# A change to a kernel

A Trainium2 kernel in raw Bass. Each change is traced through the code before it is run; then its result is given, and at the end why.

## The inputs

From the reference program:

~~~python
kernel_name = 'mk_hybrid_d2_jaxref_r8_728a81'
~~~

The reference program's inputs, by name, type and shape:

~~~text
L0_attn_a_x: float32 [2, 1024, 128]
L0_attn_a_W_qkv: float32 [128, 384]
L0_attn_a_b_qkv: float32 [384]
L0_attn_a_A_qkv: float32 [128, 8]
L0_attn_a_B_qkv: float32 [8, 384]
L0_attn_a_W_proj: float32 [128, 128]
L0_attn_a_b_proj: float32 [128]
L0_attn_a_A_proj: float32 [128, 8]
L0_attn_a_B_proj: float32 [8, 128]
L0_attn_b_w_attn: float32 [384, 128]
L0_attn_b_b_attn: float32 [384]
L0_attn_b_w_proj: float32 [128, 128]
L0_attn_b_b_proj: float32 [128]
L0_ffn_W_r: float32 [128, 128]
L0_ffn_W_k: float32 [128, 128]
L0_ffn_W_v: float32 [128, 128]
L0_ffn_mu_r: float32 [128]
L0_ffn_mu_k: float32 [128]
L1_attn_a_W_in: float32 [192, 128]
L1_attn_a_W_gate: float32 [192, 128]
L1_attn_a_conv_w: float32 [192, 1, 4]
L1_attn_a_conv_b: float32 [192]
L1_attn_a_W_out: float32 [128, 192]
L1_attn_a_rg_in_w: float32 [192, 192]
L1_attn_a_rg_in_b: float32 [192]
L1_attn_a_rg_gate_w: float32 [192, 192]
L1_attn_a_rg_gate_b: float32 [192]
L1_attn_a_forget_lambda: float32 [192]
L1_attn_a_mlp_gate_w: float32 [192, 128]
L1_attn_a_mlp_up_w: float32 [192, 128]
L1_attn_a_mlp_down_w: float32 [128, 192]
L1_attn_a_norm1_w: float32 [128]
L1_attn_a_norm2_w: float32 [128]
L1_attn_b_Wq: float32 [128, 128]
L1_attn_b_bq: float32 [128]
L1_attn_b_Wk: float32 [128, 128]
L1_attn_b_bk: float32 [128]
L1_attn_b_Wv: float32 [128, 128]
L1_attn_b_bv: float32 [128]
L1_attn_b_Wo: float32 [128, 128]
L1_attn_b_bo: float32 [128]
L1_ffn_Wqkv: float32 [6, 128, 3072]
L1_ffn_q_scale: float32 [6, 64]
L1_ffn_k_scale: float32 [6, 64]
L1_ffn_Wo: float32 [6, 1024, 128]
L1_ffn_ln_g: float32 [6, 128]
L1_ffn_ln_b: float32 [6, 128]
L1_ffn_W1: float32 [6, 128, 682]
L1_ffn_b1: float32 [6, 682]
L1_ffn_W2: float32 [6, 341, 128]
L1_ffn_b2: float32 [6, 128]
~~~

## The kernel

This version passes the check below. Parts that the changes do not touch are left out, as marked.

~~~python
from contextlib import ExitStack, contextmanager
import numpy as np
import concourse.bass as bass
from concourse import mybir
F32, F32R, BF16 = mybir.dt.float32, mybir.dt.float32r, mybir.dt.bfloat16
ACT = mybir.ActivationFunctionType
ALU = mybir.AluOpType
AX = mybir.AxisListType
B, N, C = 2, 1024, 128
TILES = B * N // 128
BT = N // 128
PAD = 32
XW = PAD + N + 32
# ... lines 14 to 19 left out
QC = 96
CHUNKS = -(-N // QC)
QW = CHUNKS * QC
DEPTH = 6
INNER = 341
KB = 80
HID = 192
def shape_constants():
    i = np.arange(128)
    out = {"c_ident": np.eye(128, dtype=np.float32)}
    j, q = i[:, None], np.arange(QC)[None, :]
# ... lines 31 to 33 left out
    for h in range(2):
        for e, unit, ok in [(6 * h + c, 6 * h + c, band) for c in range(6)] + [(12 + h, 6 * h, first)]:
            E[0:QC, e, :] = np.where(ok, 0.0, NEG).T
            E[96 + unit, e, :] = 1.0
    out["c_E"] = E.reshape(128, -1)
    blocks = np.zeros((128, 7, KB), np.float32)
    i48, j80 = np.arange(48)[:, None], np.arange(KB)[None, :]
# ... lines 41 to 44 left out
    out["c_blocks"] = blocks.reshape(128, -1)
# ... lines 46 to 73 left out
def build(nc, I, out):
# ... lines 75 to 101 left out
    PS = ctx.enter_context(nc.psum_tensor("PS", [128, 8, 512], F32))
# ... lines 103 to 105 left out
        at = size = 0
    arena = XT = wbuf = causal_kq = causal_qk = None
    def cut(n, at=None):
# ... lines 109 to 115 left out
    ident_b = sb("ident_b", [128, 128], BF16)
# ... lines 117 to 149 left out
    def setup():
        st = cut(3000, 0)
        with stage("loaded", "made") as (block, loaded, made):
            @block.sync
            def _(sp):
                sp.dma_start(x_tok[:, :, :], I["L0_attn_a_x"].rearrange("b (t p) c -> p (b t) c", p=128)).then_inc(loaded, 16)
                sp.dma_start(ident[:, :], I["c_ident"]).then_inc(loaded, 16)
                sp.dma_start(st[:, 0:128], I["c_causal_kq"]).then_inc(loaded, 16)
                sp.dma_start(st[:, 896:1024], I["c_causal_qk"]).then_inc(loaded, 16)
# ... lines 159 to 166 left out
            def _(dve):
                dve.wait_ge(loaded, 4 * 16)
                nc.vector.tensor_copy(ident_b[:, :], ident[:, :])
# ... lines 170 to 220 left out
    def channel_mix():
        w_r, w_k, w_v = (wbuf[:, 128 * n:128 * n + 128] for n in range(3))
        mu = wbuf[:, 384:388]
        layernorm_to_xt([(w_r, I["t_W_r"]), (w_k, I["t_W_k"]), (w_v, I["t_W_v"]),
                         (mu[:, 0:1], I["L0_ffn_mu_r"].rearrange("(p o) -> p o", o=1)),
                         (mu[:, 1:2], I["L0_ffn_mu_k"].rearrange("(p o) -> p o", o=1))])
# ... lines 227 to 290 left out
    def attend(kind, room):
# ... lines 292 to 302 left out
        nothing = cut(64).bitcast(BF16)
# ... lines 304 to 314 left out
        def row(name, lo, n):
            return I[name][lo:lo + n].rearrange("(o n) -> o n", o=1).broadcast_to([128, n])
        def column(n, name, lo):
            return b_cols[:, n:n + 1], I[name][lo:lo + 128].rearrange("(p o) -> p o", o=1)
        loads = [(signs, I["c_signs"]), (select, I["c_select"])]
        if lora:
            loads += [(w_qkv, I["L0_attn_a_W_qkv"]), (w_p, I["L0_attn_a_W_proj"]),
                      (a_qkv_t, I["t_A_qkv"]), (b_qkv, I["L0_attn_a_B_qkv"]), (a_p_t, I["t_A_proj"]), (b_p_lora, I["L0_attn_a_B_proj"])]
            loads += [column(0, "L0_attn_a_b_qkv", 0), column(1, "L0_attn_a_b_qkv", 128)]
            loads += [(b_v, row("L0_attn_a_b_qkv", 256, 128)), (b_p, row("L0_attn_a_b_proj", 0, 128))]
        elif causal:
            loads += [(w_qkv, I["t_w_attn"]), (w_p, I["t_w_proj"])]
            loads += [column(0, "L0_attn_b_b_attn", 0), column(1, "L0_attn_b_b_attn", 128)]
            loads += [(b_v, row("L0_attn_b_b_attn", 256, 128)), (b_p, row("L0_attn_b_b_proj", 0, 128))]
        else:
            loads += [(wbuf[:, 0:128], I["t_Wq"]), (wbuf[:, 128:256], I["t_Wk"]), (wbuf[:, 256:384], I["t_Wv"]), (w_p, I["t_Wo"])]
# ... lines 331 to 355 left out
        def late(t, slot):
            names = []
            if slot == 0:
                names += [("piece", g, f) for g in range(1, HGROUPS) for f in range(4) if piece_step(g, f) == t]
                names += [("rows", half) for half in range(2 * HGROUPS) if found_in(half) + 1 == t]
            else:
                names += [("V", k) for k, at in enumerate((-3, -2, 2 * STEPS + 4, 2 * STEPS + 8)) if at == t]
# ... lines 363 to 372 left out
        with stage("delta", "weights", "spread_made", "grouped", "b_spread", "biases", "full", "free4", "free5", "free7", "made_first", "made", "preset", "vb_ready",
# ... lines 374 to 388 left out
            def _(sp):
                for half in range(2 * HGROUPS):
                    i, hf = half // 2, half % 2
                    taken(sp, "rows", half)
# ... lines 393 to 396 left out
            def _(pool):
# ... lines 398 to 406 left out
                def own_values(i):
                    taken(pool, "V", 2 * (i // 4) + 1)
# ... lines 409 to 426 left out
            def _(pe):
# ... lines 428 to 435 left out
                def maximum(g, couple, h):
# ... lines 437 to 443 left out
                    r = slice(32 * (2 * m + h), 32 * (2 * m + h) + 32)
                    last = nc.tensor.matmul(bank[:, 0:keys], q[r, 128 * qt:128 * qt + 128], k[r, 512 * kh:512 * kh + keys],
                                            start=True, stop=not masked, tile_position=(32 * (2 * m + h), 0), skip_group_check=True)
                    if not masked:
                        last.then_inc(full, 1)
                def mask_maximum(g, couple):
                    qt, kh, m = couple
                    if causal and kh == qt // 4:
                        for h in range(2):
                            bank, keys = PS[:, RING[number["max", g, couple, h] % 3], :], keys_of(qt, kh)
                            nc.tensor.matmul(bank[:, keys - 128:keys], ident_b[:, :], causal_qk[:, :], start=False, stop=True,
                                             skip_group_check=True).then_inc(full, 1)
                def scores(u):
# ... lines 457 to 463 left out
                    for h in range(2):
                        at = 32 * (2 * (u % 2) + h)
                        last = nc.tensor.matmul(PS[:, 2 * (u % 2) + h, first_q:512], k[at:at + 32, 128 * kt:128 * kt + 128],
                                                q[at:at + 32, 512 * hf + first_q:512 * hf + 512],
                                                start=True, stop=not masked, tile_position=(at, 0), skip_group_check=True)
                    if not masked:
                        last.then_inc(st_full, 1)
                def mask_scores(u):
                    hf, kt = steps[u // 2 % STEPS]
                    if causal and kt >= 4 * hf:
                        first_q = first_query(hf, kt)
                        for h in range(2):
                            last = nc.tensor.matmul(PS[:, 2 * (u % 2) + h, first_q:first_q + 128], ident_b[:, :], causal_kq[:, :], start=False, stop=True,
                                                    skip_group_check=True)
                        last.then_inc(st_full, 1)
                def values(t, part):
# ... lines 480 to 487 left out
                    if causal and kt > 0:
                        nc.tensor.matmul(PS[:, 6, :].rearrange("p (a n) -> p a n", a=4), nothing, nothing.unsqueeze(1).broadcast_to([128, 4, 128]),
                                         start=False, stop=False, skip_group_check=True)
                    if lo < hi:
                        for hh in range(4):
                            last = nc.tensor.matmul(PS[32 * hh:32 * hh + 32, 6, lo:hi], VB[i % 2][:, kt, hh, :],
                                                    PT[(2 * t + hh // 2) % 6][:, 512 * (hh % 2) + lo:512 * (hh % 2) + hi],
                                                    start=kt == 0 and part == 0, stop=t == last_step(2 * i + hf), tile_position=(0, 32 * hh),
                                                    skip_group_check=True)
                    if part == 1:
                        last.then_inc(pv_done, 1)
                def fills(t, slot):
                    for name in late(t, slot):
# ... lines 501 to 503 left out
                        if name[0] == "rows":
                            pe.wait_ge(m_ready, name[1] + 1)
                            last = nc.tensor.matmul(bank_for(*name)[0:16, 0:128], neg_max[name[1] % 2], ident_b[:, :], start=True, stop=True)
                        elif name[0] == "V":
# ... lines 508 to 543 left out
            def _(act):
# ... lines 545 to 557 left out
                def rows(half):
                    bank, bank_free = filled(act, "rows", half)
# ... lines 560 to 575 left out
                for t in range(START, ALL + 3):
# ... lines 577 to 581 left out
                    for name in late(t, 0):
                        if name[0] == "rows":
                            rows(name[1])
# ... lines 585 to 589 left out
            def _(dve):
# ... lines 591 to 618 left out
                def negate(half, last):
                    hf = half % 2
                    taken(dve, "max", half // 2, last, 1)
                    if half >= 2:
                        dve.wait_ge(full, number["rows", half - 2] + 1)
                    nc.vector.tensor_reduce(neg_max[half % 2].rearrange("p (h q) -> p h q", h=4).unsqueeze(3), maxima[:, :, 4 * hf:4 * hf + 4, :],
                                            AX.X, ALU.max, negate=True).then_inc(m_ready, 1)
                def values_in(k):
                    bank, bank_free = filled(dve, "V", k)
# ... lines 628 to 640 left out
                for t in range(START, ALL + 3):
                    for slot, (g, couple) in enumerate(couples_at(t)):
# ... lines 643 to 647 left out
                        for name in late(t, slot):
                            if name[0] == "V":
# ... lines 650 to 682 left out
    def rg_lru():
# ... lines 684 to 689 left out
        at = [0]
# ... lines 691 to 703 left out
        for dst, name in ((w_in, "t_W_in"), (w_gate, "t_W_gate"), (w_mg, "t_mlp_gate"), (w_mu, "t_mlp_up")):
            loads.append((dst, I[name]))
        for dst, name in ((w_ig, "t_rg_in"), (w_rg, "t_rg_gate"), (w_out, "t_W_out"), (w_md, "t_mlp_down")):
            for m, p, n, lo in PLACES:
                loads.append((dst[m][p:p + n, :], I[name][lo:lo + n, :]))
        for m, p, n, lo in PLACES:
            loads.append((vec[m][p:p + n, 0:4], I["conv_w"][lo:lo + n, :]))
            for c, name in enumerate(("L1_attn_a_conv_b", "L1_attn_a_rg_in_b", "L1_attn_a_rg_gate_b", "L1_attn_a_forget_lambda")):
                loads.append((vec[m][p:p + n, 4 + c:5 + c], I[name][lo:lo + n].rearrange("(p o) -> p o", o=1)))
        for m, name in enumerate(("L1_attn_a_norm1_w", "L1_attn_a_norm2_w")):
            loads.append((norms[:, m:m + 1], I[name].rearrange("(p o) -> p o", o=1)))
# ... lines 715 to 733 left out
        with stage(*names) as (block, full, free0, free1, free2, free3, free4, free5, free6, free7, padded, alink, dlink, sp_y, sq1, rs1, h_ready,
# ... lines 735 to 750 left out
            def _(pe):
# ... lines 752 to 756 left out
                def warm(bank, times):
                    for _ in range(times):
                        nc.tensor.matmul(bank.rearrange("p (a n) -> p a n", a=4), ident_b[:, :], ident_b[:, :].unsqueeze(1).broadcast_to([128, 4, 128]),
# ... lines 760 to 762 left out
                def expand_tail(name, weights, src, j):
                    bank = bank_for(name, j)
                    for b in range(2):
                        last = nc.tensor.matmul(bank[64 * b:64 * b + 64, :], weights[:, 128:192], q(src, 2 * b + j), start=True, stop=True,
                                                tile_position=(0, 64 * b), skip_group_check=True)
                    last.then_inc(full, 1)
                def contract(name, weights, src, j, lo, n):
                    banks = [bank_for(name, 2 * b + j) for b in range(2)]
                    for b in range(2):
                        nc.tensor.matmul(banks[b], weights[0][:, lo:lo + n], q(src[0], 2 * b + j), start=True, stop=False)
                    for b in range(2):
                        r = slice(64 * b, 64 * b + 64)
                        nc.tensor.matmul(banks[b], weights[1][r, lo:lo + n], q(src[1], j)[r, :], start=False, stop=True,
                                         tile_position=(64 * b, 0)).then_inc(full, 1)
                def contract_tail(name, weights, src, j):
                    bank = bank_for(name, j)
                    for b in range(2):
                        nc.tensor.matmul(bank[64 * b:64 * b + 64, :], weights[0][:, 128:192], q(src[0], 2 * b + j), start=True, stop=False,
                                         tile_position=(0, 64 * b), skip_group_check=True)
                    for b in range(2):
                        r = slice(64 * b, 64 * b + 64)
                        last = nc.tensor.matmul(bank[r, :], weights[1][r, 128:192], q(src[1], j)[r, :], start=False, stop=True,
                                                tile_position=(64 * b, 64 * b), skip_group_check=True)
# ... lines 786 to 822 left out
                for n, k in enumerate(MAINS):
                    b, j = k // 2, k % 2
                    r = slice(64 * b, 64 * b + 64)
                    bank = bank_for("y", k)
                    for t in range(4):
                        nc.tensor.matmul(bank[:, 128 * t:128 * t + 128], q(x2, k)[:, 128 * t:128 * t + 128], ident[:, :], start=t == 0, stop=False,
                                         skip_group_check=True)
                    pe.wait_ge(e_mu, n + 1)
                    for t in range(4):
                        nc.tensor.matmul(bank[:, 128 * t:128 * t + 128], q(act_up[0], k)[:, 128 * t:128 * t + 128], w_md[0], start=False, stop=False,
                                         skip_group_check=True)
                    pe.wait_ge(e_mu, 5 + j)
                    for t in range(4):
                        last = nc.tensor.matmul(bank[:, 128 * t:128 * t + 128], q(act_up[1], j)[r, 128 * t:128 * t + 128], w_md[1][r, :],
                                                start=False, stop=True, tile_position=(64 * b, 0), skip_group_check=True)
                    last.then_inc(full, 1)
            @block.scalar
            def _(act):
# ... lines 841 to 863 left out
                def sigmoid(name, dst, bias, main, done):
                    for k in MAINS if main else range(2):
# ... lines 866 to 868 left out
                        act.sem_inc(done, 1)
# ... lines 870 to 894 left out
            def _(dve):
# ... lines 896 to 946 left out
                for k in MAINS:
# ... lines 948 to 950 left out
                    dve.sem_inc(e_mix, 1)
# ... lines 952 to 954 left out
                def gate_up(name, dst, k):
# ... lines 956 to 960 left out
                    dve.sem_inc(e_mu, 1)
# ... lines 962 to 969 left out
    def window_layers(last):
        room = ExitStack()
        Room.uses += 1
        def own(name, shape, dt=F32):
            return room.enter_context(nc.sbuf_tensor(f"{name}_{Room.uses}", shape, dt))
        x_parts = [[own(f"x_{name}{b}", [128, XW], F32R) for name in ("high", "low")] for b in range(B)]
        w_qk, w_v, w_o = own("w_qk", [128, 256]), own("w_v", [128, 2, 128]), [own(f"w_o{m}", [128, C]) for m in range(2)]
        wqk_parts = [own(f"w_qk_{name}", [128, 256], F32R) for name in ("high", "low")]
        wv_parts = [own(f"w_v_{name}", [128, 256], F32R) for name in ("high", "low")]
        raw, rot = own("raw", [128, BT, 256]), own("rot", [128, BT, 256])
        cross = [own(f"cross{m}", [128, 1024]) for m in range(2)]
        squares = own("squares", [128, 1024])
        kT = [own(f"kT{m}", [128, XW]) for m in range(2)]
        qT = [own(f"qT{m}", [128, QW]) for m in range(2)]
        kT_b = [own(f"kT_b{m}", [128, XW], BF16) for m in range(2)]
        qT_b = [own(f"qT_b{m}", [128, QW], BF16) for m in range(2)]
        V = [own(f"V{m}", [128, CHUNKS, 256]) for m in range(2)]
        oT = [own(f"oT{m}", [128, QW]) for m in range(2)]
        PT = [own(f"PT{m}", [128, 2, 4 * QC]) for m in range(2)]
        log_den = own("log_den", [128, 4 * QC])
        rec_den = [own(f"rec_den{m}", [128, 4 * QC]) for m in range(2)]
        base_a, base_b, tab_a, tab_b = (own(name, [128, BT, 128]) for name in ("base_a", "base_b", "tab_a", "tab_b"))
        scales, swapped = own("scales", [128, 128]), own("swapped", [128, 128])
        xs, staged = own("xs", [128, 2, BT, C // 2]), own("staged", [128, BT, C // 2])
        n_parts = [own(f"n_{name}", [128, N], F32R) for name in ("high", "low")]
        gated = [own(f"gated{n}", [128, N]) for n in range(3)]
        w1, w2 = own("w1", [128, 2 * INNER]), own("w2", [128, 3, C])
        w1_parts = [own(f"w1_{name}", [128, 2 * INNER], F32R) for name in ("high", "low")]
        ff_cols, b2_row = own("ff_cols", [128, 8]), own("b2_row", [128, C])
# ... lines 999 to 1005 stand in the diff
        st_E, st_mask = (V[m][:, :, :].rearrange("p c n -> p (c n)")[:, 0:n] for m, n in ((0, 14 * 128), (1, 7 * KB)))
        normed_tok = gated[0][:, :].rearrange("p (t c) -> p t c", t=BT)
        nT = gated[1]
        def shifted_columns(part, f):
            lo = PAD + 512 * f
            return part[0:64, lo:lo + 512], part[64:128, lo + 1:lo + 513 - f]
        GROUPS = (range(0, 5), range(5, 11))
        STEPS = (range(0, 4), range(4, 8), range(8, 11))
        NS = len(STEPS)
        def present(l, b, p):
            if isinstance(l, int) and l == DEPTH:
                return False, p == 0, p <= 1, p == 1, 1 <= p <= 6
            start = isinstance(l, int) and b == 0
            late = not (start and p < 2)
            return True, not (start and p == 0), late, late and p % 2 == 1, not start
        def late_names(l, b, p, slot):
            a, bb, oo, yy, ff = present(l, b, p)
            names = []
            if yy:
                names += {0: ["Y0"], 1: ["Y1"]}.get(slot, [])
            if a:
                values_of = {0: {0: [0], 5: [1], 1: [2, 3], 3: [4, 5]}, 7: {}}.get(p, {5: [0], 3: [1]} if p % 2 else {0: [2], 5: [3], 1: [4], 3: [5]})
                names += [f"V{f}" for f in values_of.get(slot, ())] + {2: ["K0", "q0"], 4: ["K1", "q1"]}.get(slot, [])
            if ff:
# ... lines 1030 to 1045 left out
        def fill(l, b, p, name):
            if isinstance(l, int):
                return IN_FIRST[b, p, name] if l == 0 else N0 + K * (DEPTH - 1) + IN_TAIL[b, p, name]
            return l * K + (N0 - K + IN_LAYER[b, p, name])
        def before(l, b, p, name):
            if isinstance(l, int):
                return fill(l, b, p, name) // 4
            return l * (K // 4) + (N0 - K + IN_LAYER[b, p, name]) // 4
        def bank_of(l, b, p, name):
            if isinstance(l, int):
                return fill(l, b, p, name) % 4
            return (N0 + IN_LAYER[b, p, name]) % 4
        def need(eng, s, value):
            if not (isinstance(value, int) and value <= 0):
# ... lines 1060 to 1075 left out
        with stage("full", "free0", "free1", "free2", "free3", "max_turned", "rows_made", "wqk_in", "wqk_split", "wv_in", "wv_split", "wo_in", "scales_in", "tab_a_made", "tab_b_made",
                   "st_full", "exp_done", "pv_full", "ln_done", "den_done", "o_done",
                   "raw_in", "sq_done", "red_done", "bounded", "ln2_done", "rn_ready", "cross_done", "add_done", "rot_done", "cast_done",
                   "ff_in", "w1_split", "staged_in", "xs_in", "b2_added", "stat", "lnv", "rs", "normed", "nl_done", "xh_in", "passed",
                   "bases_in", "loaded", "zeroed", "consts_made", "set_stat", "set_lnv", "set_rs", "set_normed", "set_turned", "set_high", "set_low", "summed", "stored") as (
# ... lines 1081 to 1083 left out
                ff_in, w1_split, staged_in, xs_in, b2_added, stat, lnv, rs, normed, nl_done, xh_in, passed,
                bases_in, loaded, zeroed, consts_made, set_stat, set_lnv, set_rs, set_normed, set_turned, set_high, set_low, summed, stored):
# ... lines 1086 to 1092 left out
            def need_apart(eng, s, value):
                need(eng, s, value)
                if not isinstance(value, int):
                    eng.sem_inc(passed, 1)
# ... lines 1097 to 1099 left out
            def _(sp):
                def qk_weights(layer, p):
                    sp.dma_start(w_qk[:, :], I["w_pairs"][bass.ds(layer * PAIRS + p, 1), :, 0:256].rearrange("o p n -> (o p) n")).then_inc(wqk_in, 16)
                def v_weights(layer, j):
                    sp.dma_start(w_v[:, :, :], I["w_pairs"][bass.ds(layer * PAIRS + 2 * j, 2), :, 256:384].rearrange("o p n -> p o n")).then_inc(wv_in, 16)
                def scale_rows(layer):
                    for n, name in enumerate(("L1_ffn_q_scale", "L1_ffn_k_scale")):
                        src = I[name][bass.ds(layer, 1), :]
                        for dst, lo, at in ((scales, 0, 64 * n), (scales, 32, 64 * n + 32), (swapped, 32, 64 * n), (swapped, 0, 64 * n + 32)):
                            sp.dma_start(dst[:, at:at + 32], src[:, lo:lo + 32].broadcast_to([128, 32])).then_inc(scales_in, 16)
                def ff_weights(layer):
                    sp.dma_start(w1[:, :], I["L1_ffn_W1"][bass.ds(layer, 1), :, :].rearrange("o p n -> (o p) n")).then_inc(ff_in, 16)
                    for n, (lo, width) in enumerate(FF):
                        sp.dma_start(w2[0:width, n, :], I["L1_ffn_W2"][bass.ds(layer, 1), lo:lo + width, :].rearrange("o p n -> (o p) n")).then_inc(ff_in, 16)
                    sp.dma_start(ff_cols[:, :], I["ff_cols"][bass.ds(layer, 1), :, :].rearrange("o p n -> (o p) n")).then_inc(ff_in, 16)
                    sp.dma_start(b2_row[:, :], I["L1_ffn_b2"][bass.ds(layer, 1), :].broadcast_to([128, C])).then_inc(ff_in, 16)
                def position(l, b, p):
                    a, bb, oo, yy, ff = present(l, b, p)
                    it = item(l, b, p)
                    following = l if b == 0 or not a else (l + 1) % DEPTH if isinstance(l, int) else sp.snap((l + 1) % DEPTH)
# ... lines 1120 to 1123 left out
                    if a and p % 2 == 1:
                        if yy:
                            need_apart(sp, full, fill(l, b, p, "Y1") + 1)
                        for m in range(2):
                            src = I["w_out_pairs"][bass.ds(l * PAIRS + (p - 1 + m), 1), :, :]
# ... lines 1129 to 1133 left out
                        sp.dma_start(xs[0:1, 1, 1:BT, :], staged[127:128, 0:BT - 1, :]).then_inc(xs_in, 16)
                    if a:
                        if b == 1 and p == 1:
                            need(sp, tab_a_made, l + 1)
                            need(sp, tab_b_made, l + 1)
                            scale_rows(following)
                        need_apart(sp, wqk_split, it * 2 + 4)
                        if p < 6:
                            qk_weights(l, p + 2)
                        else:
                            qk_weights(following, p - 6)
                        if p % 2 == 0:
                            j = p // 2
                            need(sp, wv_split, ff_index(l, b) * 8 + (8 + 2 * j + 4))
                            if j < 2:
                                v_weights(l, j + 2)
                            else:
                                v_weights(following, j - 2)
                qk_weights(0, 0)
                sp.dma_start(base_a[:, :, :], I["c_rot_a"].rearrange("p (t n) -> p t n", t=BT)).then_inc(bases_in, 16)
                sp.dma_start(base_b[:, :, :], I["c_rot_b"].rearrange("p (t n) -> p t n", t=BT)).then_inc(bases_in, 16)
                v_weights(0, 0)
                scale_rows(0)
                sp.dma_start(st_E, I["c_E"]).then_inc(loaded, 16)
                sp.dma_start(st_mask, I["c_blocks"]).then_inc(loaded, 16)
                sp.wait_ge(wqk_split, 2)
                qk_weights(0, 1)
                sp.wait_ge(wv_split, 2)
                v_weights(0, 1)
                ff_weights(0)
                layers(sp, position, lambda: None)
                if last:
                    for b in range(B):
                        sp.wait_ge(summed, 1 if b == 0 else 3)
                        sp.dma_start(out[b, :, :].rearrange("(t p) c -> p t c", p=128), x_tok[:, BT * b:BT * b + BT, :]).then_inc(stored, 16)
                    sp.wait_ge(stored, 32)
            @block.tensor
            def _(pe):
                def bank_for(l, b, p, name):
                    need(pe, free[bank_of(l, b, p, name)], before(l, b, p, name))
                    return PS[:, bank_of(l, b, p, name), :]
                def maximum(l, b, p, g):
# ... lines 1176 to 1183 stand in the diff
                                at = QC * c + 48 * u
                                last = nc.tensor.matmul(banks[h][64 * u:64 * u + 48, KB * i:KB * i + KB], qT_b[par][64 * h:64 * h + 64, at:at + 48],
                                                        kT_b[par][64 * h:64 * h + 64, at:at + KB], start=False, stop=True,
                                                        tile_position=(64 * h, 64 * u), skip_group_check=True)
                    last.then_inc(full, 2)
                def scores(l, b, p, r, s):
                    chunks = STEPS[s]
                    par = (p + 1) % 2
                    if s == 0:
                        need(pe, rows_made, r + 1)
                    need(pe, exp_done, r * NS + s)
                    for i, c in enumerate(chunks):
                        g = int(c in GROUPS[1])
                        for h in range(2):
                            e = 12 + h if c == 0 else 6 * h + c - GROUPS[g][0]
# ... lines 1199 to 1208 stand in the diff
                        pe.wait_ge(set_normed, 4 * k + 4)
                        for t in range(4 * k, 4 * k + 4):
                            last = nc.tensor.transpose(PS[:, 4 + k, 128 * (t % 4):128 * (t % 4) + 128], x_run[:, t, :], ident[:, :])
                        last.then_inc(set_turned, 1)
                def second_batch():
                    turn_in(1)
                    pe.wait_ge(zeroed, ZEROED)
                    pe.wait_ge(consts_made, 4)
                def values(r, s, pair):
                    chunks = STEPS[s]
                    need(pe, exp_done, r * NS + (s + 1))
                    need(pe, o_done, r * NS + s)
                    for i, c in enumerate(chunks):
                        for h in range(2):
                            at = 128 * (pair % 2) + 64 * h
                            nc.tensor.matmul(PS[64 * h:64 * h + 64, 6, QC * i:QC * i + QC], V[pair // 2 % 2][:, c, at:at + 64],
                                             PT[s % 2][:, h, QC * i:QC * i + QC], start=True, stop=True, tile_position=(0, 64 * h))
                    for h in range(2):
                        last = nc.tensor.matmul(PS[64 * h:64 * h + 64, 7, 0:QC * len(chunks)], ones[:, 0:64], PT[s % 2][:, h, 0:QC * len(chunks)],
                                                start=True, stop=True, tile_position=(0, 64 * h))
                    last.then_inc(pv_full, 1)
                def query_keys(l, b, p, i):
                    if i == 0:
                        if isinstance(l, int) and l == 0 and p == 0:
                            pe.wait_ge(set_low, 4 * b + 4)
                        need(pe, wqk_split, item(l, b, p) * 2 + 2)
                        if p == 0 and not isinstance(l, int):
                            if b == 0:
                                taken(pe, l - 1, 1, 7, "X1")
                            else:
                                taken(pe, l, 0, 7, "X1")
                    bank = bank_for(l, b, p, f"Q{i}")
                    for j in range(2):
                        t = 2 * i + j
                        for n, (m, w) in enumerate(PRODUCTS):
                            last = nc.tensor.matmul(bank[:, 256 * j:256 * j + 256], x_parts[b][m][:, PAD + 128 * t:PAD + 128 * t + 128], wqk_parts[w][:, :],
                                                    start=n == 0, stop=n == 2)
                    last.then_inc(full, 1)
                def max_rows(l, b, p):
                    need(pe, exp_done, (item(l, b, p) - 1) * NS)
# ... lines 1249 to 1257 stand in the diff
                        need(pe, o_done, (item(l, b, p) - 1) * NS)
                        need(pe, wo_in, (item(l, b, p) - 1) * 16)
                    bank = bank_for(l, b, p, f"Y{f}")
                    for j in range(4):
                        t = 4 * f + j
                        for m in range(2):
                            last = nc.tensor.matmul(bank[:, 128 * j:128 * j + 128], oT[m][:, 128 * t:128 * t + 128], w_o[m][:, :], start=m == 0, stop=m == 1)
                    last.then_inc(full, 1)
                def keep_warm(n):
                    for _ in range(n):
                        nc.tensor.matmul(PS[:, 4, 0:480], ident_b[:, :], block_mask[:, 0:6, :], start=True, stop=True)
                def late(l, b, p, slot):
                    it, phi = item(l, b, p), ff_index(l, b)
                    for name in late_names(l, b, p, slot):
                        kind, f = name[0], int(name[1])
                        if kind == "Y":
                            outputs(l, b, p, f)
                        elif kind == "V":
                            j = (p + 1) // 2
                            if f == 0:
                                need(pe, wv_split, phi * 8 + (8 + 2 * j + 2))
                            bank = bank_for(l, b, p, name)
                            for c in range(2 * f, min(2 * f + 2, CHUNKS)):
                                for n, (m, w) in enumerate(PRODUCTS):
                                    last = nc.tensor.matmul(bank[:, 256 * (c % 2):256 * (c % 2) + 256], x_parts[b][m][:, QC * c:QC * c + 128], wv_parts[w][:, :],
                                                            start=n == 0, stop=n == 2)
                            last.then_inc(full, 1)
                        elif kind in "Kq":
                            need(pe, rot_done, it * 2 + (f + 1))
                            bank = bank_for(l, b, p, name)
                            lo = 0 if kind == "q" else 128
                            for j in range(4):
                                last = nc.tensor.transpose(bank[:, 128 * j:128 * j + 128], rot[:, 4 * f + j, lo:lo + 128], ident[:, :])
                            last.then_inc(full, 1)
                        elif kind == "N":
                            if f == 0 and isinstance(l, int) and l == DEPTH:
# ... lines 1294 to 1299 left out
                        elif kind in "GA":
# ... lines 1301 to 1303 left out
                            if kind == "G" and f == 0 and isinstance(l, int) and l == DEPTH:
# ... lines 1305 to 1331 left out
                def position(l, b, p):
# ... lines 1333 to 1352 left out
                    for s in range(NS - 1):
                        if bb:
                            scores(l, b, p, r, s + 1)
                            if isinstance(l, int) and l == 0 and (b, p) == (0, 1) and s == 0:
# ... lines 1357 to 1363 left out
            def _(act):
                load_ln_exp()
                def bring_in(b):
                    tiles = slice(BT * b, BT * b + BT)
# ... lines 1368 to 1397 left out
                def rows_in(r):
                    need(act, max_turned, r + 1)
                    nc.scalar.copy(R[96:128, :, :], PS[96:128, 4, 0:2 * QC].rearrange("p (g n) -> p g n", g=2)).then_inc(rows_made, 1)
                def exps(r, s):
                    n = QC * len(STEPS[s])
# ... lines 1403 to 1405 left out
                def denominators(r, s):
                    n = QC * len(STEPS[s])
                    need(act, pv_full, r * NS + (s + 1))
                    nc.scalar.activation(log_den[:, 0:n], PS[:, 7, 0:n], ACT.Ln).then_inc(ln_done, 1)
                    need(act, ln_done, r * NS + (s + 1))
                    need(act, o_done, r * NS + (s - 1))
                    nc.scalar.activation(rec_den[s % 2][:, 0:n], log_den[:, 0:n], ACT.Exp, scale=-1.0).then_inc(den_done, 1)
                def late(l, b, p, slot):
                    phi = ff_index(l, b)
                    if slot == 4 and p == 2 and present(l, b, p)[4]:
                        need(act, stat, phi * 16 + 16)
                        nc.scalar.activation(rstd[:, 0:BT], moments[:, 0:BT, 1], ACT.Ln, bias=eps_ap).then_inc(lnv, 1)
                        need(act, lnv, phi + 1)
                        nc.scalar.activation(rstd[:, 0:BT], rstd[:, 0:BT], ACT.Exp, scale=-0.5).then_inc(rs, 1)
                    for name in late_names(l, b, p, slot):
                        kind, f = name[0], int(name[1])
                        if kind in "AYZ":
                            continue
                        if kind == "N" and f == 0:
                            need(act, ff_in, (l + b) * 96)
                        bank, bank_free = filled(act, l, b, p, name)
                        if kind == "V":
                            if isinstance(l, int) and l == 0 and (b, p, f) == (0, 0, 0):
                                act.wait_ge(consts_made, 4)
                            n = min(2, CHUNKS - 2 * f)
                            nc.scalar.copy(V[(p + 1) // 2 % 2][:, 2 * f:2 * f + n, :].rearrange("p c n -> p (c n)"), bank[:, 0:256 * n]).then_inc(bank_free, 1)
                        elif kind == "K":
                            nc.scalar.copy(kT[p % 2][:, PAD + 512 * f:PAD + 512 * f + 512], bank).then_inc(bank_free, 1)
                        elif kind == "q":
                            nc.scalar.copy(qT[p % 2][:, 512 * f:512 * f + 512], bank).then_inc(bank_free, 1)
                        elif kind == "N":
                            nc.scalar.activation(nT[:, 512 * f:512 * f + 512], bank, ACT.Identity, scale=ff_cols[:, 6:7], bias=ff_cols[:, 7:8])
                            nc.scalar.activation(n_parts[0][:, 512 * f:512 * f + 512], bank, ACT.Identity, scale=ff_cols[:, 6:7],
                                                 bias=ff_cols[:, 7:8]).then_inc(bank_free, 1)
                        elif kind == "G":
                            k, n = f // 3, f % 3
                            width = FF[n][1]
                            nc.scalar.activation(gated[n][0:width, 512 * k:512 * k + 512], bank[0:width, :], ACT.Gelu,
                                                 bias=ff_cols[0:width, 3 + n:4 + n]).then_inc(bank_free, 1)
                            if f == 5:
                                load_ln_exp()
                        elif kind == "X":
                            own_token, next_token = shifted_columns(x_parts[1 - b][0], f)
                            nc.scalar.copy(own_token, bank[0:64, :])
                            nc.scalar.copy(next_token, bank[64:128, 0:512 - f]).then_inc(xh_in, 1)
                def position(l, b, p):
                    a, bb, oo, yy, ff = present(l, b, p)
# ... lines 1453 to 1484 left out
            def _(pool):
                def split(parts, w, loaded, count, done, number):
                    need(pool, loaded, count)
# ... lines 1488 to 1505 left out
                def cast(l, b, p, h):
                    taken_apart(pool, l, b, p, f"K{h}")
                    lo = PAD + 512 * h
                    nc.gpsimd.tensor_copy(kT_b[p % 2][:, lo:lo + 512], kT[p % 2][:, lo:lo + 512]).then_inc(cast_done, 1)
                    taken_apart(pool, l, b, p, f"q{h}")
                    lo = 512 * h
                    nc.gpsimd.tensor_copy(qT_b[p % 2][:, lo:lo + 512], qT[p % 2][:, lo:lo + 512]).then_inc(cast_done, 1)
# ... lines 1513 to 1548 left out
                    if ff and p == 2:
                        need(pool, ff_in, (l + b) * 96)
                        need(pool, staged_in, phi * 2 + 2)
                        x = x_run[:, BT * (1 - b):BT * (1 - b) + BT, :]
                        nc.gpsimd.tensor_tensor(x, x, b2_row[:, :].unsqueeze(1).broadcast_to([128, BT, C]), ALU.add).then_inc(b2_added, 1)
                nc.gpsimd.memset(floors[:, 0:1], -1e-24).then_inc(zeroed, 1)
                nc.gpsimd.memset(floors[:, 1:2], 65536e-24).then_inc(zeroed, 1)
                for b in range(B):
                    for part in x_parts[b]:
                        nc.gpsimd.memset(part[:, 0:PAD + 1].bitcast(F32), 0.0).then_inc(zeroed, 1)
                        nc.gpsimd.memset(part[:, PAD + N:XW].bitcast(F32), 0.0).then_inc(zeroed, 1)
                split_qk(0)
                split_v(0)
                for m in range(2):
                    for k in (kT[m], kT_b[m]):
                        nc.gpsimd.memset(k[:, 0:PAD], 0.0).then_inc(zeroed, 1)
                        nc.gpsimd.memset(k[:, PAD + N:XW], 0.0).then_inc(zeroed, 1)
                    for z in (qT[m][:, N:QW], qT_b[m][:, N:QW], max_parts[m][:, :]):
                        nc.gpsimd.memset(z, 0.0).then_inc(zeroed, 1)
                nc.gpsimd.memset(R[:, :, :], 0.0).then_inc(zeroed, 1)
                nc.gpsimd.memset(xs[0:1, 1, 0, :], 0.0).then_inc(zeroed, 1)
                pool.wait_ge(zeroed, ZEROED)
                for g in range(2):
                    nc.gpsimd.tensor_copy(R[0:QC, g, :], ident_b[0:QC, 0:QC]).then_inc(consts_made, 1)
                pool.wait_ge(loaded, 32)
                nc.gpsimd.tensor_copy(E[:, :, :].rearrange("p e n -> p (e n)"), st_E).then_inc(consts_made, 1)
                nc.gpsimd.tensor_copy(block_mask[:, :, :].rearrange("p c n -> p (c n)"), st_mask).then_inc(consts_made, 1)
                pool.wait_ge(bases_in, 32)
                layers(pool, position, lambda: None)
            @block.vector
# ... lines 1579 to 1585 stand in the diff
                                                negate=True).then_inc(bank_free, 1)
                def by_cosine(l, b, p, i):
                    need(dve, raw_in, item(l, b, p) * 4 + (i + 1))
                    bank, bank_free = filled(dve, l, b, p, f"Q{i}")
                    nc.vector.tensor_tensor(rot[:, 2 * i:2 * i + 2, :].rearrange("p t (w h d) -> p (t w) h d", w=2, h=2),
                                            bank.rearrange("p (c h d) -> p c h d", c=4, h=2),
                                            tab_a[:, 2 * i:2 * i + 2, :].rearrange("p t (w d) -> p (t w) d", d=64).unsqueeze(2).broadcast_to([128, 4, 2, 64]),
                                            ALU.mult).then_inc(bank_free, 1)
                def norms(l, b, p, h):
                    it = item(l, b, p)
                    need(dve, sq_done, it * 2 + (h + 1))
                    need(dve, rn_ready, it * 2 + (h - 1))
                    nc.vector.tensor_reduce(norms2[h][:, :], squares[:, :].rearrange("p (c d) -> p c d", d=64), AX.X, ALU.add).then_inc(red_done, 1)
                def add_sine(l, b, p, h):
                    taken(dve, l, b, p, f"Q{2 * h}")
                    taken(dve, l, b, p, f"Q{2 * h + 1}")
                    need(dve, cross_done, item(l, b, p) * 4 + (2 * h + 2))
                    d = rot[:, 4 * h:4 * h + 4, :].rearrange("p t n -> p (t n)")
                    nc.vector.tensor_tensor(d, d, cross[h][:, :], ALU.add).then_inc(add_done, 1)
                def normalise(l, b, p, h):
                    it = item(l, b, p)
# ... lines 1607 to 1610 left out
                def quotients(r, s, par):
                    chunks = STEPS[s]
                    lo, n = QC * chunks[0], QC * len(chunks)
                    need(dve, den_done, r * NS + (s + 1))
                    nc.vector.tensor_tensor(oT[par][:, lo:lo + n], PS[:, 6, 0:n], rec_den[s % 2][:, 0:n], ALU.mult).then_inc(o_done, 1)
# ... lines 1616 to 1621 left out
                def late(l, b, p, slot):
                    phi, ff = ff_index(l, b), present(l, b, p)[4]
                    if ff and p == 2 and slot == 0 and isinstance(l, int) and l == DEPTH:
                        taken(dve, l, b, 1, "Y1")
                        add_run(slice(0, BT))
# ... lines 1627 to 1639 left out
                    for name in late_names(l, b, p, slot):
# ... lines 1641 to 1649 left out
                        elif kind == "Z":
# ... lines 1651 to 1653 left out
                            if isinstance(l, int) and l == DEPTH:
                                taken(dve, l, b, p, name)
                                add_run(slice(BT + 4 * f, BT + 4 * f + 4))
# ... lines 1657 to 1751 left out
    for name, of in _TRANSPOSED.items():
# ... lines 1753 to 1776 left out
def kernel(**inputs):
# ... lines 1778 to 1781 left out
    I = {name: nc.dram_tensor("in_" + name, a.shape, mybir.dt.from_np(a.dtype), kind="ExternalInput").ap() for name, a in arrays.items()}
    out = nc.dram_tensor("out", (B, N, C), F32, kind="ExternalOutput").ap()
    build(nc, I, out)
    results = run_bass_kernel_spmd(nc, [{"in_" + name: a for name, a in arrays.items()}], core_ids=[0]).results
    return results[0]["out"]
~~~

## The check

Each version is built for the chip and then run in the instruction-level simulator with its race detector on. The run must end, and the outputs must be finite and agree with the reference within bounds. A version can fail by a data race, a semaphore race, a deadlock, NaN or inf, wrong values, a read of memory that it has not written, or a refusal by the build. The simulator fills memory that was never written with NaN and refuses most reads of bytes that still belong to an earlier tile.

## Change 1, to the kernel above

~~~diff
--- before.py
+++ after.py
@@ -999,7 +999,7 @@
         E = own("E", [128, 14, 128], BF16)
         block_mask = own("block_mask", [128, 7, KB], BF16)
         R = own("R", [128, 2, QC], BF16)
-        max_parts = [own(f"max_parts{g}", [128, 32], BF16) for g in range(2)]
+        max_parts = [own(f"max_parts{g}", [128, 128], BF16) for g in range(2)]
         norms2 = [own(f"norms2_{m}", [128, 16]) for m in range(2)]
         inv_norm = [own(f"inv_norm{m}", [128, 16]) for m in range(2)]
         floors = own("floors", [128, 2])
@@ -1176,8 +1176,13 @@
                     r, par, n = item(l, b, p) - 1, (p + 1) % 2, len(GROUPS[g])
                     need(pe, cast_done, r * 4 + (2 * g + 2))
                     banks = [bank_for(l, b, p, f"x{2 * g + h}") for h in range(2)]
-                    for h in range(2):
-                        nc.tensor.matmul(banks[h][:, 0:KB * n], ident_b[:, :], block_mask[:, g:g + n, :], start=True, stop=True)
+                    if not isinstance(l, int):
+                        pe.sem_inc(passed, 1)
+                    for turn in range(2):
+                        for u in range(2):
+                            r = slice(64 * u, 64 * u + 64)
+                            nc.tensor.matmul(banks[(u + turn) % 2][r, 0:KB * n], ident_b[r, r], block_mask[r, g:g + n, :], start=True, stop=True,
+                                             tile_position=(64 * u, 64 * u), skip_group_check=True)
                     for i, c in enumerate(GROUPS[g]):
                         for u in range(2):
                             for h in range(2):
@@ -1199,10 +1204,12 @@
                             nc.tensor.matmul(PS[:, 4 + h, QC * i:QC * i + QC], E[:, e, :], R[:, g, :], start=i == 0, stop=True,
                                              skip_group_check=True)
                     for i, c in enumerate(chunks):
-                        for h in range(2):
-                            last = nc.tensor.matmul(PS[:, 4 + h, QC * i:QC * i + QC], kT[par][64 * h:64 * h + 64, QC * c:QC * c + 128],
-                                                    qT[par][64 * h:64 * h + 64, QC * c:QC * c + QC], start=False, stop=True,
-                                                    tile_position=(64 * h, 0), skip_group_check=True)
+                        for w in range(2):
+                            for h in range(2):
+                                key = QC * c + 64 * w
+                                last = nc.tensor.matmul(PS[64 * w:64 * w + 64, 4 + h, QC * i:QC * i + QC], kT[par][64 * h:64 * h + 64, key:key + 64],
+                                                        qT[par][64 * h:64 * h + 64, QC * c:QC * c + QC], start=False, stop=True,
+                                                        tile_position=(64 * h, 64 * w), skip_group_check=True)
                     last.then_inc(st_full, 1)
                 def turn_in(b):
                     for k in range(2 * b, 2 * b + 2):
@@ -1249,9 +1256,8 @@
                     for g in range(2):
                         taken(pe, l, b, p, f"x{2 * g}")
                         taken(pe, l, b, p, f"x{2 * g + 1}")
-                        last = nc.tensor.matmul(PS[96:128, 4, QC * g:QC * g + QC].rearrange("p (u n) -> p u n", u=2), max_parts[g][:, :],
-                                                ident_b[:, :].rearrange("p (u n) -> p u n", u=2)[:, :, 0:48], start=True, stop=True,
-                                                tile_position=(0, 96))
+                        last = nc.tensor.matmul(PS[:, 4, QC * g:QC * g + QC].rearrange("p (u n) -> p u n", u=2), max_parts[g][:, :],
+                                                ident_b[:, :].rearrange("p (u n) -> p u n", u=2)[:, :, 0:48], start=True, stop=True)
                     last.then_inc(max_turned, 1)
                 def outputs(l, b, p, f):
                     if f == 0:
@@ -1579,7 +1585,7 @@
             def _(dve):
                 def maxima(l, b, p, g):
                     r, n = item(l, b, p) - 1, len(GROUPS[g])
-                    found = max_parts[g][:, 0:12].rearrange("p (h c) -> p h c", h=2)[:, :, 0:n]
+                    found = max_parts[g][:, 96:108].rearrange("p (h c) -> p h c", h=2)[:, :, 0:n]
                     for h in range(2):
                         bank, bank_free = filled(dve, l, b, p, f"x{2 * g + h}")
                         nc.vector.tensor_reduce(found[:, h, :].unsqueeze(2), bank[:, 0:KB * n].rearrange("p (c k) -> p c k", k=KB), AX.X, ALU.max,
~~~

### Trace

1. The hunks, in order.
- Hunk 1: `max_parts[g]` grows from `[128, 32]` to `[128, 128]` BF16.
- Hunk 2, `maximum`: adds `pe.sem_inc(passed, 1)` for a non-integer `l`. The two full-array mask matmuls become four 64×64 tiles at (0,0) and (64,64) into `banks[0]` and `banks[1]` (ring banks 0 to 3). The name `r` is rebound to a slice.
- Hunk 3, `scores`: each key matmul into banks 4 and 5 splits into two, by `w`, at tile (64h, 64w).
- Hunk 4, `max_rows`: the output grows from `PS[96:128, 4, ...]` to `PS[:, 4, ...]`, and the tile position is dropped.
- Hunk 5, `maxima`: `found` moves from columns 0:12 to 96:108 of `max_parts[g]`.

2. Hunks 1, 4 and 5, the data. Are all 128 columns of `max_parts` written before `max_rows` reads them? The memset loop covers `max_parts[m][:, :]` with one instruction per m, as before. The number of `zeroed` increments is therefore unchanged and `ZEROED` still holds. `maxima` writes columns 96 + 6h + c. With `max_parts[g]` stationary, column j lands on output partition j, so the maxima arrive on partitions 96 to 107. Before the change, column j went to partition 96 + j through tile (0, 96), which is the same place. `rows_in` copies `PS[96:128, 4, 0:192]`, and `E[96 + unit, e, :] = 1.0` selects the same rows. Growth is 2 × 192 = 384 bytes a partition. The values agree.

3. Hunk 4, the wider write. Partitions 0 to 95 of bank 4, columns 0:192, now receive zeros. Who still reads them? `exps` reads the scores in banks 4 and 5. `max_rows` opens with `need(pe, exp_done, (item(l, b, p) - 1) * NS)`, which counts all three exps of the previous item. The exps body is left out, so its exact read range is not visible, but the wait is on the count and not on a partition range. In the setup, `turn_in` writes `PS[:, 4 + k, ...]`, with k = 0, 1 for b = 0, so bank 4. The reader of that bank is left out of `bring_in`. `query_keys` at l = 0, p = 0 waits `set_low >= 4b + 4`, and `max_rows` first occurs at p = 1, later on the same queue. With `start=True` for g = 0 and again for g = 1, the second clears bits but leaves data, and nothing accumulates onto g = 0's columns. `scores` at s = 0 waits `rows_made >= r + 1` before it overwrites bank 4. The `exp_done` wait closes this one.

4. Hunk 2, the name `r`. `r * 4 + (2 * g + 2)` is evaluated before the rebinding. The printed remainder of `maximum` uses `at`, `par`, `u`, `h` and `i`, and ends with `last.then_inc(full, 2)`. No later line uses `r` as a number.

5. Hunk 2, the added `pe.sem_inc(passed, 1)`. In the printed code `passed` appears in `need_apart` as `eng.sem_inc(passed, 1)`, right after a wait with a symbolic value, called from sp. No printed line waits on `passed`. It serves as a spacer after waits, and here it follows the `cast_done` wait and the two `free` waits of `bank_for`. An extra increment changes no threshold that is printed. Lines 1086 to 1092 and the body of `taken_apart` are left out, so other uses of `passed` cannot be checked.

6. Hunk 2, the values. The four matmuls in issue order:
- M1 (turn 0, u 0): `banks[0][0:64]`, rows 0:64, tile (0,0).
- M2 (turn 0, u 1): `banks[1][64:128]`, rows 64:128, tile (64,64).
- M3 (turn 1, u 0): `banks[1][0:64]`, tile (0,0).
- M4 (turn 1, u 1): `banks[0][64:128]`, tile (64,64).

`ident_b[r, r]` is a 64×64 identity starting at partition 64u, as does `block_mask[r, ...]`, so each half copies its own mask rows. The widths are KB × 5 = 400 for g = 0 and KB × 6 = 480 for g = 1, both within 512. The Trainium skill's page "PSUM — Partial Sum Buffer" states that a first matmul clears bits only over the bank and the quadrants it writes. M4 therefore leaves the bits of M1 set. The later `start=False` matmuls onto `64u:64u+48` accumulate correctly.

7. Hunk 2, do two row tiles meet in one bank? M2 (row tile 64) and M3 (row tile 0) are adjacent and both write `banks[1]`. M2 writes quadrants 2 and 3, M3 quadrants 0 and 1. Their tiles are disjoint, so they can overlap in time. The same page quotes AWS that different row tiles cannot access one bank at once, but its measurements raise the collision per bank × quadrant, and pairs of engines on different quadrants of one bank ran clean. Two row tiles on different quadrants of one bank are not reported as measured there. By the quadrant rule M2 and M3 are apart. By the stricter bank rule they are exposed, and so are M1 and M4.

8. The neighbours after M4. The score matmuls follow, for i = 0:
- S1: `banks[0][0:48]`, tile (0,0).
- S2: `banks[1][0:48]`, tile (64,0).
- S3: `banks[0][64:112]`, tile (0,64).
- S4: `banks[1][64:112]`, tile (64,64).

Same bank and quadrants with a different row tile occurs twice. M3 (row tile 0) and S2 (row tile 64) share `banks[1]` quadrants 0 and 1. M4 (row tile 64) and S3 (row tile 0) share `banks[0]` quadrants 2 and 3. Before the change the mask matmuls filled the whole array, so no tile could run beside them.

9. Is M3 done before S2 starts? S1 lies between them and uses tile (0,0), the cells of M3, with other weights, so S1 streams behind M3. The Trainium skill's page "TensorE: Matmul & The Clock Gate" states that matmuls start and end in program order, so S2 starts no earlier than S1. For M4 and S3 the instructions between are S1 at (0,0) and S2 at (64,0). S2 has the row group of M4, and that page lets a weight load overlap a running matmul only when the row group differs, the background buffer aside. S2 also streams from the same rows 64:128 as M4. S3 starts after S2. Each pair is thus separated by a matmul on the earlier one's row tile, which is queue structure and not a semaphore.

10. Hunk 3. For c = 10, w = 1: key = 960 + 64 = 1024, and the slice ends at 1088 = XW, in bounds; the pad was zeroed. For c = 0 the halves are 0:64 and 64:128, and for c = 5 they are 480:544 and 544:608. Among the key matmuls, bank 4 + h is written only by row tile 64h. The preceding `E` matmuls use the full array and set the bits on all four quadrants, so `start=False` adds. `st_full` still rises once per call, on the last matmul.

11. Weighing. No printed line gives wrong values, an unwritten read, a changed count or an illegal operand. The riskiest new accesses are the mask tiles of steps 7 to 9. M2 and M3 are kept apart by `banks[(u + turn) % 2][r, ...]` landing on disjoint quadrants. M4 and S3 are kept apart by S2 at `tile_position=(64 * h, 64 * u)` between them. A bank conflict is possible under a bank-wide rule but not certain, and the unseen uses of `passed` rank below it. The forecast is a pass, with a PSUM bank conflict as the most likely failure.

Verdict before the run: it passes the check (chance of passing: 62 in 100).

### Result

The version failed with a data race.

~~~text
PsumBankConflict: PSUM bank conflict (core 0): PE WRITE(PS) and the earlier PE WRITE(PS) both use PSUM bank 1, partitions 0-31, and nothing orders them: the earlier instruction is PE instruction #4884 and engine PE is only synchronized with PE instructions through #4861. PSUM collision: two Tensor Engine matmuls from different row tiles (stationary operands at SBUF partitions 0 and 64, tiling mode 64x64) write the same PSUM bank quadrant (partitions 0-63 and 0-47) without ordering. The PE array runs different row tiles of one tiling mode concurrently; on trn2 this is NRT error 1004 (PSUM_COLLISION) at 4 or more fp32 columns per matmul and silently wrong sums at 1-2 columns.
Prior Instruction I-13856 :  PE Matmult out=[dt.float32@PS_set+512:[[4096, 64], [1, 400]]] in=[dt.bfloat16@block_mask_8_set:[[560, 64], [1, 400]], dt.bfloat16@ident_b_set:[[128, 64], [1, 64]]] start_tensor_calc=True stop_tensor_calc=True tile_size=(64, 64) tile_position=(0, 0) 
Current Instruction I-13859 :  PE Matmult out=[dt.float32@PS_set+512:[[4096, 48], [1, 80]]] in=[dt.bfloat16@kT_b0_8_set+69632:[[1088, 64], [1, 80]], dt.bfloat16@qT_b0_8_set+67584:[[1056, 64], [1, 48]]] start_tensor_calc=False stop_tensor_calc=True tile_size=(64, 64) tile_position=(64, 0) 
~~~

## Trying a fix

Step 8 names this pair and step 9 wrongly clears it: I-13856 is M3, row tile 0, and I-13859 is S2, row tile 64, both in bank 1 partitions 0-31. M4 and S3 repeat it. Mask tiles contracting all 128 rows remove the row-tile split, as `contract_tail` does.

~~~diff
--- before.py
+++ after.py
@@ -1182,6 +1182,6 @@
                         for u in range(2):
                             r = slice(64 * u, 64 * u + 64)
-                            nc.tensor.matmul(banks[(u + turn) % 2][r, 0:KB * n], ident_b[r, r], block_mask[r, g:g + n, :], start=True, stop=True,
-                                             tile_position=(64 * u, 64 * u), skip_group_check=True)
+                            nc.tensor.matmul(banks[(u + turn) % 2][r, 0:KB * n], ident_b[:, r], block_mask[:, g:g + n, :], start=True, stop=True,
+                                             tile_position=(0, 64 * u), skip_group_check=True)
                     for i, c in enumerate(GROUPS[g]):
                         for u in range(2):
~~~

Each mask tile becomes 128x64 at (0, 64u), a different tiling mode from the 64x64 scores, and `ident_b[:, r]` still selects mask rows 64u to 64u+63. `contract_tail` already follows a (0, 64b) tile with a (64b, 64b) tile in one bank without a wait. Counts and space are unchanged. The remaining risk is a fault hidden behind the first, in the split `scores` or the wider `max_rows` write; a pass is likely. Chance of passing: 88 in 100.

The patched version passed the check.

The run confirms that the patched version has no conflict the check can see; it was not run on a chip. The patch cures the fault: the 128x64 mask tiles have no second row tile, and their mode is not that of the scores. It gives up the 64x64 shape of the mask tiles, and with it their split by rows, but keeps four half-width pieces, two in each bank. The other hunks passed together with it.

## Why change 1 failed

The rule that decides the case is in the message: two row tiles of one tiling mode may not write one bank quadrant without ordering. The Trainium skill's page "PSUM — Partial Sum Buffer" gives the same collision as measured; its AWS quote forbids the whole bank, which is wider than the message.

The score matmuls of `maximum` stand unchanged from the original kernel. There the mask came from full-array matmuls, outside the 64x64 mode, and among the tiles `banks[h]` met only row tile 64h.

The hazard exists on the chip. Whether M4 and S1 in between happen to prevent the overlap of M3 and S2 there was not tried.

The trace in hindsight. Step 8 found the pair: "M3 (row tile 0) and S2 (row tile 64) share `banks[1]` quadrants 0 and 1." Step 9 dismissed it: "S1 streams behind M3 ... so S2 starts no earlier than S1." That assumes that the start of S1 means M3 has finished writing. The page cited there says that one matmul's drain overlaps the next one's fill, and that row tiles start about 4 ns apart. Program order of starts and ends does not exclude overlap.

Step 9 itself conceded "queue structure and not a semaphore", while the AWS text used in step 7 leaves that synchronisation to software. The printed code has no wait between the mask loop and `for i, c in enumerate(GROUPS[g])`; the patched version has none either, and passes by the shape of its mask tiles.

Step 11's "M4 and S3 are kept apart by S2" rests on the same assumption. That pair is likely a second conflict; the failing run stopped before S3. Step 11's "A bank conflict is possible under a bank-wide rule but not certain" is also wrong: M3 and S2 share a bank and quadrants, so the narrower quadrant rule is already broken, and that is the rule the message applies.

To carry over. When a full-array matmul is split into tiles, list bank, quadrants and row tile for each piece and for the tiled matmuls that follow it. Two row tiles of one tiling mode on one bank quadrant need a wait or an explicit drain between them; otherwise give each bank quadrant a single row tile, or use pieces that span all rows and so belong to another mode; a matmul of the same mode queued in between did not count as ordering here.
